# Layer 3 reoriented to produce a row of results, with a double-buffered result row stored to DRAM pair by pair

A Trainium2 kernel in raw Bass, reviewed for correctness before it was run.

## The reference

~~~python
import numpy as np
import jax
import jax.numpy as jnp
def _softmax(x, axis=-1):
    return jax.nn.softmax(x, axis=axis)
def _gelu(x):
    return jax.nn.gelu(x, approximate=True)
def _silu(x):
    return jax.nn.silu(x)
def _sigmoid(x):
    return jax.nn.sigmoid(x)
def _layernorm(x, axis=-1, eps=1e-05):
    m = jnp.mean(x, axis=axis, keepdims=True)
    v = jnp.var(x, axis=axis, keepdims=True)
    return (x - m) / jnp.sqrt(v + eps)
def _scatter_add(tgt, idx, src, axis=0):
    return tgt.at[idx].add(src)
def _segment_sum(src, seg, n):
    return jax.ops.segment_sum(src, seg, n)
kernel_name = 'mk_dlrm_tower_d1_rec_r8_e66ad3'
def setup_inputs(seed: int=0):
    np.random.seed(seed)
    _w = jnp.asarray
    def _rec_inputs():
        import jax
        import jax.numpy as jnp
        _tk = jax.random.key(seed)
        ids = jnp.stack([jax.random.randint(jax.random.fold_in(_tk, 200 + f), (2048,), 0, v, jnp.int32) for f, v in enumerate([12500, 1250, 1250, 1250, 1000, 1000, 1250, 12500, 12500, 125000, 12500, 1000, 1250, 1000, 12500, 12500, 1000, 1250, 1000, 12500, 1000, 1250, 1000, 1000, 12500, 1250])], axis=1)
        tbl_0 = 0.05 * jax.random.normal(jax.random.fold_in(_tk, 500 + 0), (12500, 128), jnp.float32)
        tbl_1 = 0.05 * jax.random.normal(jax.random.fold_in(_tk, 500 + 1), (1250, 128), jnp.float32)
        tbl_2 = 0.05 * jax.random.normal(jax.random.fold_in(_tk, 500 + 2), (1250, 128), jnp.float32)
        tbl_3 = 0.05 * jax.random.normal(jax.random.fold_in(_tk, 500 + 3), (1250, 128), jnp.float32)
        tbl_4 = 0.05 * jax.random.normal(jax.random.fold_in(_tk, 500 + 4), (1000, 128), jnp.float32)
        tbl_5 = 0.05 * jax.random.normal(jax.random.fold_in(_tk, 500 + 5), (1000, 128), jnp.float32)
        tbl_6 = 0.05 * jax.random.normal(jax.random.fold_in(_tk, 500 + 6), (1250, 128), jnp.float32)
        tbl_7 = 0.05 * jax.random.normal(jax.random.fold_in(_tk, 500 + 7), (12500, 128), jnp.float32)
        tbl_8 = 0.05 * jax.random.normal(jax.random.fold_in(_tk, 500 + 8), (12500, 128), jnp.float32)
        tbl_9 = 0.05 * jax.random.normal(jax.random.fold_in(_tk, 500 + 9), (125000, 128), jnp.float32)
        tbl_10 = 0.05 * jax.random.normal(jax.random.fold_in(_tk, 500 + 10), (12500, 128), jnp.float32)
        tbl_11 = 0.05 * jax.random.normal(jax.random.fold_in(_tk, 500 + 11), (1000, 128), jnp.float32)
        tbl_12 = 0.05 * jax.random.normal(jax.random.fold_in(_tk, 500 + 12), (1250, 128), jnp.float32)
        tbl_13 = 0.05 * jax.random.normal(jax.random.fold_in(_tk, 500 + 13), (1000, 128), jnp.float32)
        tbl_14 = 0.05 * jax.random.normal(jax.random.fold_in(_tk, 500 + 14), (12500, 128), jnp.float32)
        tbl_15 = 0.05 * jax.random.normal(jax.random.fold_in(_tk, 500 + 15), (12500, 128), jnp.float32)
        tbl_16 = 0.05 * jax.random.normal(jax.random.fold_in(_tk, 500 + 16), (1000, 128), jnp.float32)
        tbl_17 = 0.05 * jax.random.normal(jax.random.fold_in(_tk, 500 + 17), (1250, 128), jnp.float32)
        tbl_18 = 0.05 * jax.random.normal(jax.random.fold_in(_tk, 500 + 18), (1000, 128), jnp.float32)
        tbl_19 = 0.05 * jax.random.normal(jax.random.fold_in(_tk, 500 + 19), (12500, 128), jnp.float32)
        tbl_20 = 0.05 * jax.random.normal(jax.random.fold_in(_tk, 500 + 20), (1000, 128), jnp.float32)
        tbl_21 = 0.05 * jax.random.normal(jax.random.fold_in(_tk, 500 + 21), (1250, 128), jnp.float32)
        tbl_22 = 0.05 * jax.random.normal(jax.random.fold_in(_tk, 500 + 22), (1000, 128), jnp.float32)
        tbl_23 = 0.05 * jax.random.normal(jax.random.fold_in(_tk, 500 + 23), (1000, 128), jnp.float32)
        tbl_24 = 0.05 * jax.random.normal(jax.random.fold_in(_tk, 500 + 24), (12500, 128), jnp.float32)
        tbl_25 = 0.05 * jax.random.normal(jax.random.fold_in(_tk, 500 + 25), (1250, 128), jnp.float32)
        _rk = jax.random.fold_in(_tk, 7)
        r_dense_features = -0.000520686 + 1.00062 * jax.random.normal(jax.random.fold_in(_rk, 101), (2048, 128), jnp.float32)
        W_top1 = 0.0405887 * jax.random.normal(jax.random.fold_in(_tk, 801), (607, 512), jnp.float32)
        W_top2 = 0.0441942 * jax.random.normal(jax.random.fold_in(_tk, 802), (512, 256), jnp.float32)
        W_top3 = 0.0625 * jax.random.normal(jax.random.fold_in(_tk, 803), (256, 1), jnp.float32)
        b_top1 = jnp.zeros((512,), jnp.float32)
        b_top2 = jnp.zeros((256,), jnp.float32)
        return (r_dense_features, ids, tbl_0, tbl_1, tbl_2, tbl_3, tbl_4, tbl_5, tbl_6, tbl_7, tbl_8, tbl_9, tbl_10, tbl_11, tbl_12, tbl_13, tbl_14, tbl_15, tbl_16, tbl_17, tbl_18, tbl_19, tbl_20, tbl_21, tbl_22, tbl_23, tbl_24, tbl_25, W_top1, b_top1, W_top2, b_top2, W_top3)
    r_dense_features, ids, tbl_0, tbl_1, tbl_2, tbl_3, tbl_4, tbl_5, tbl_6, tbl_7, tbl_8, tbl_9, tbl_10, tbl_11, tbl_12, tbl_13, tbl_14, tbl_15, tbl_16, tbl_17, tbl_18, tbl_19, tbl_20, tbl_21, tbl_22, tbl_23, tbl_24, tbl_25, W_top1, b_top1, W_top2, b_top2, W_top3 = _rec_inputs()
    def _L0_rec_setup():
        import jax, jax.numpy as jnp
        import numpy as np
        F = 26
        B, D = (2048, 128)
        _IU0, _IU1 = np.triu_indices(F + 1, k=1)
        _IU0 = jnp.asarray(_IU0)
        _IU1 = jnp.asarray(_IU1)
        key = jax.random.key(seed)
        k1, k2 = jax.random.split(key)
        dense_features = jax.random.normal(k1, (B, D), dtype=jnp.float32)
        sparse_features = jax.random.normal(k2, (B, F, D), dtype=jnp.float32)
        return {'dense_features': dense_features, 'sparse_features': sparse_features}
    _L0_rec_all = _L0_rec_setup()
    _L0_rec_in = {k: v for k, v in _L0_rec_all.items() if k in ()}
    del _L0_rec_all
    return {'r_dense_features': r_dense_features, 'ids': ids, 'tbl_0': tbl_0, 'tbl_1': tbl_1, 'tbl_2': tbl_2, 'tbl_3': tbl_3, 'tbl_4': tbl_4, 'tbl_5': tbl_5, 'tbl_6': tbl_6, 'tbl_7': tbl_7, 'tbl_8': tbl_8, 'tbl_9': tbl_9, 'tbl_10': tbl_10, 'tbl_11': tbl_11, 'tbl_12': tbl_12, 'tbl_13': tbl_13, 'tbl_14': tbl_14, 'tbl_15': tbl_15, 'tbl_16': tbl_16, 'tbl_17': tbl_17, 'tbl_18': tbl_18, 'tbl_19': tbl_19, 'tbl_20': tbl_20, 'tbl_21': tbl_21, 'tbl_22': tbl_22, 'tbl_23': tbl_23, 'tbl_24': tbl_24, 'tbl_25': tbl_25, 'W_top1': W_top1, 'b_top1': b_top1, 'W_top2': W_top2, 'b_top2': b_top2, 'W_top3': W_top3}
def reference(r_dense_features, ids, tbl_0, tbl_1, tbl_2, tbl_3, tbl_4, tbl_5, tbl_6, tbl_7, tbl_8, tbl_9, tbl_10, tbl_11, tbl_12, tbl_13, tbl_14, tbl_15, tbl_16, tbl_17, tbl_18, tbl_19, tbl_20, tbl_21, tbl_22, tbl_23, tbl_24, tbl_25, W_top1, b_top1, W_top2, b_top2, W_top3):
    import jax
    import jax.numpy as jnp
    def _L0_rec_ref(dense_features, sparse_features):
        import jax, jax.numpy as jnp
        import numpy as np
        F = 26
        B, D = (2048, 128)
        _IU0, _IU1 = np.triu_indices(F + 1, k=1)
        _IU0 = jnp.asarray(_IU0)
        _IU1 = jnp.asarray(_IU1)
        combined = jnp.concatenate([dense_features[:, None, :], sparse_features], axis=1)
        interactions = jnp.einsum('bfd,bgd->bfg', combined, combined)
        interactions_flat = interactions[:, _IU0, _IU1]
        return jnp.concatenate([dense_features, interactions_flat], axis=1)
    e = jnp.stack([tbl_0[ids[:, 0]], tbl_1[ids[:, 1]], tbl_2[ids[:, 2]], tbl_3[ids[:, 3]], tbl_4[ids[:, 4]], tbl_5[ids[:, 5]], tbl_6[ids[:, 6]], tbl_7[ids[:, 7]], tbl_8[ids[:, 8]], tbl_9[ids[:, 9]], tbl_10[ids[:, 10]], tbl_11[ids[:, 11]], tbl_12[ids[:, 12]], tbl_13[ids[:, 13]], tbl_14[ids[:, 14]], tbl_15[ids[:, 15]], tbl_16[ids[:, 16]], tbl_17[ids[:, 17]], tbl_18[ids[:, 18]], tbl_19[ids[:, 19]], tbl_20[ids[:, 20]], tbl_21[ids[:, 21]], tbl_22[ids[:, 22]], tbl_23[ids[:, 23]], tbl_24[ids[:, 24]], tbl_25[ids[:, 25]]], axis=1)
    z = _L0_rec_ref(r_dense_features, e)
    z = z.reshape(z.shape[0], -1)
    h = jnp.concatenate([z, r_dense_features], axis=1)
    h = jnp.maximum(h @ W_top1 + b_top1, 0.0)
    h = jnp.maximum(h @ W_top2 + b_top2, 0.0)
    y = h @ W_top3
    return y
_drawn_inputs = setup_inputs
def setup_inputs(seed=0):
    import zlib
    import numpy as np
    out = dict(_drawn_inputs(seed))
    spreads = {'b_top1': (0.0, 0.1), 'b_top2': (0.0, 0.1)}
    factors = {}
    for name, (base, spread) in spreads.items():
        noise = np.random.default_rng([zlib.crc32(name.encode()), seed]).standard_normal(out[name].shape)
        drawn = base * np.exp(spread * noise) if base else spread * noise
        out[name] = jnp.asarray(drawn.astype(out[name].dtype))
    for name, factor in factors.items():
        out[name] = (out[name] * factor).astype(out[name].dtype)
    return out
~~~

## The kernel before

This version passed the check below.

~~~python
from contextlib import ExitStack
import concourse.bass as bass
from concourse import mybir
F32 = mybir.dt.float32
I32 = mybir.dt.int32
U32 = mybir.dt.uint32
F32R = mybir.dt.float32r
ALU = mybir.AluOpType
ACT = mybir.ActivationFunctionType
B, D, F = 2048, 128, 26
C = F + 1
T = 128
PAIR = 2 * T
NP = B // PAIR
N1, N2 = 512, 256
QUAD = 4
GS = T // 4
COLS = 2
EACH = 4 // COLS
WIDE = 128 // COLS
BLK = EACH * C
BLKC = EACH * F
GB = 8
NG = GS // GB
NH = NG // 2
RISE = WIDE * (COLS - 1) + BLK
HALF = C // 2
RPC = 9
KP = RPC * HALF
NCH = C * HALF // KP
M1, M2 = N1 // 128, N2 // 128
SEL = 9
VS = 1000
VC = -(-VS // 128)
VP = VS // VC
SPRAY = VP // 16 * 16
STAGES = 2 * BLKC * GS // (VC * D)
RING = 3
IDS_PARTS = -(-SEL // 2)
HELD = 4
FIRST = 3
PARTS = (0, 2, 5, SEL)
NGATHER = F - SEL
QUADS = [range(k, min(k + QUAD, NGATHER)) for k in range(0, NGATHER, QUAD)]
NQ = len(QUADS)
HIGH = -(1 << 12)
def feature_order(sizes):
    last = [n for n in range(F) if sizes[n] == VS][-SEL:]
    return [n for n in range(F) if n not in last] + last
def pair_rows():
    rows = [C * p + k for p in range(C - 1) for k in range(HALF)]
    return rows + list(range(HALF, 2 * HALF))
def selections(q, first, second):
    if first:
        starts = [0] + [FIRST + p * (SEL - FIRST) // (NQ - 1) for p in range(NQ)]
        return range(starts[q], starts[q + 1])
    start = 1 if second else 2
    q, n = q - start, NQ - start
    if q < 0:
        return range(0)
    return range(HELD + q * (SEL - HELD) // n, HELD + (q + 1) * (SEL - HELD) // n)
def place(k, first):
    return (k // 2, k % 2) if k < HELD and not first else (k % 2, 0)
def program(nc, x_t, ids, ids_t, tables, w_dense, w_pairs, b1, w2, b2, w3, out):
    ctx = ExitStack()
    with ctx:
        def sb(name, shape, dt=F32):
            return ctx.enter_context(nc.sbuf_tensor(name, shape, dt))
        def ps(name):
            return ctx.enter_context(nc.psum_tensor(name, [128, 512], F32))
        def sem(name):
            return ctx.enter_context(nc.semaphore(name))
        square = nc.dram_tensor("square", (C * F, PAIR), F32, kind="Internal").ap()
        ident = sb("ident", [128, 128])
        index = sb("index", [T, 2 * NP * F], I32)
        rows = [sb(f"rows{a}", [T, NGATHER, D]) for a in range(2)]
        feats = [sb(f"feats{a}", [D, GS, 4, C]) for a in range(2)]
        both_prods = sb("prods", [128, 2 * BLKC * GS])
        prods = [both_prods[:, a * BLKC * GS:(a + 1) * BLKC * GS].rearrange("p (c g) -> p c g", c=BLKC)
                 for a in range(2)]
        piece = [both_prods[:, k * VC * D:(k + 1) * VC * D].rearrange("p (c d) -> p c d", c=VC)
                 for k in range(STAGES)]
        pairs = sb("pairs", [KP, NCH, PAIR])
        ids_all = [sb(f"ids_all{b}", [128, SEL, PAIR], I32) for b in range(2)]
        row_of = sb("row_of", [128, VC], I32)
        onehot = [sb(f"onehot{k}", [128, VC, PAIR], F32R) for k in range(RING)]
        high = [sb(f"high{k}", [128, VC, D], F32R) for k in range(SEL)]
        low = [sb(f"low{k}", [128, VC, D], F32R) for k in range(SEL)]
        dense = sb("dense", [D, B])
        h1 = sb("h1", [128, M1, PAIR])
        h2 = sb("h2", [128, M2, PAIR])
        wdense = sb("wdense", [D, N1])
        wagain = h1.rearrange("p m s -> p (m s)")[:, 0:N1]
        wpairs = sb("wpairs", [KP, NCH, N1])
        w2s = sb("w2s", [128, M1, N2])
        w3s = sb("w3s", [128, M2])
        b1s = sb("b1s", [128, M1])
        b2s = sb("b2s", [128, M2])
        y = sb("y", [T, B // T])
        p_turn = [ps(f"p_turn{k}") for k in range(2)]
        p_pair = ctx.enter_context(nc.psum_tensor("p_gram", [128, 2, 512], F32))
        p_gram = [p_pair[:, k, :] for k in range(2)]
        masked = p_pair.rearrange("p b (c d) -> p (b c) d", d=D)
        p_sel = [ps(f"p_sel{k}") for k in range(2)]
        p_mlp = ps("p_mlp")
        p_rows = ps("p_rows")
        def bank1(m, tail):
            return (p_turn + p_sel)[m] if tail else p_mlp
        def bank2(m, tail):
            return p_gram[m] if tail else p_mlp
        s_zero = sem("s_zero")
        s_ident = sem("s_ident")
        s_row_of = sem("s_row_of")
        s_rows_kept = sem("s_rows_kept")
        s_dense = sem("s_dense")
        s_weights = sem("s_weights")
        s_wdense = sem("s_wdense")
        s_table = [sem(f"s_table{k}") for k in range(SEL)]
        s_masked = sem("s_masked")
        s_high = sem("s_high")
        s_low = sem("s_low")
        s_index = sem("s_index")
        s_rows = [[sem(f"s_rows{a}_{q}") for q in range(NQ)] for a in range(2)]
        s_turned = sem("s_turned")
        s_feats = sem("s_feats")
        s_fdense = sem("s_fdense")
        s_ids_all = [sem(f"s_ids_all{b}") for b in range(2)]
        s_first_ids = [sem(f"s_first_ids{n}") for n in range(len(PARTS) - 2)] + [s_ids_all[0]]
        s_onehot = sem("s_onehot")
        s_sel = sem("s_sel")
        s_fsel = sem("s_fsel")
        s_gram = sem("s_gram")
        s_prods = sem("s_prods")
        s_stored = [sem(f"s_stored{a}") for a in range(2)]
        s_pairs = sem("s_pairs")
        s_last = [sem(f"s_last{c}") for c in range(NCH)]
        s_h1 = sem("s_h1")
        s_h1r = sem("s_h1r")
        s_h2 = sem("s_h2")
        s_h2r = sem("s_h2r")
        s_y = sem("s_y")
        s_yr = sem("s_yr")
        s_out = sem("s_out")
        s_passed = sem("s_passed")
        def store_quarter(queue, a, js):
            for j in js:
                dst = square.rearrange("(f g) s -> f g s", g=F)
                lo = a * T + j * GS
                at, part = WIDE * (j // EACH) + C * (j % EACH), F * (j % EACH)
                queue.dma_start(dst[:, :, lo:lo + GS], prods[a][at:at + C, part:part + F, :]).then_inc(s_stored[a], 16)
        def load_chunks(queue, tiles, chunks):
            at, n = tiles[0] * T, len(tiles) * T
            for c in chunks:
                done = s_last[min(c, NCH - 1)] if tiles == (1,) else s_pairs
                k = min(RPC, C - 1 - c * RPC)
                if c < NCH:
                    src = bass.AP(square.tensor, C * RPC * c * PAIR + at,
                                  [[C * PAIR, k], [PAIR, HALF], [1, n]])
                    queue.dma_start(pairs[0:k * HALF, c, at:at + n], src).then_inc(done, 16)
                else:
                    src = bass.AP(square.tensor, HALF * PAIR + at, [[PAIR, HALF], [1, n]])
                    queue.dma_start(pairs[KP - HALF:KP, NCH - 1, at:at + n], src).then_inc(done, 16)
        block = ctx.enter_context(nc.Block())
        @block.sync
        def _(sp):
            def load_ids_all(i, b):
                src = ids_t[bass.ds(i, 1), :].to_broadcast([128, SEL * PAIR])
                sp.dma_start(ids_all[b].rearrange("p k s -> p (k s)"), src).then_inc(s_ids_all[b], 16)
            def load_first_ids(n):
                ks = slice(PARTS[n], PARTS[n + 1])
                src = ids_t[0:1, ks.start * PAIR:ks.stop * PAIR].to_broadcast([128, (ks.stop - ks.start) * PAIR])
                sp.dma_start(ids_all[0][:, ks, :].rearrange("p k s -> p (k s)"), src)\
                  .then_inc(s_first_ids[n], 16)
            def load_ids_part(i, b, p):
                ks = slice(2 * p, min(2 * p + 2, SEL))
                seen = (4, 6, 8, 9, 10)[p]
                sp.wait_ge(s_onehot, SEL * (i - 2) + seen)
                sp.sem_inc(s_passed, 1)
                src = ids_t[bass.ds(i, 1), ks.start * PAIR:ks.stop * PAIR].to_broadcast([128, (ks.stop - ks.start) * PAIR])
                sp.dma_start(ids_all[b][:, ks, :].rearrange("p k s -> p (k s)"), src).then_inc(s_ids_all[b], 16)
            def load_weights():
                sp.dma_start(wdense[:, :], w_dense[0, :, :]).then_inc(s_weights, 16)
                sp.dma_start(wagain, w_dense[1, :, :]).then_inc(s_weights, 16)
                sp.dma_start(wpairs[:, :, :], w_pairs.rearrange("c p n -> p c n")).then_inc(s_weights, 16)
                sp.dma_start(w2s[:, :, :], w2.rearrange("(k p) n -> p k n", p=128)).then_inc(s_weights, 16)
                sp.dma_start(w3s[:, :], w3).then_inc(s_weights, 16)
                sp.dma_start(b1s[:, :], b1).then_inc(s_weights, 16)
                sp.dma_start(b2s[:, :], b2).then_inc(s_weights, 16)
            sp.dma_start(index[:, :], ids).then_inc(s_index, 16)
            load_first_ids(0)
            for k in range(SEL):
                t = tables[F - 1 - k].rearrange("(p c) d -> p c d", c=VC)
                raw = piece[k % STAGES]
                if k >= STAGES:
                    sp.wait_ge(s_low, k - STAGES + 1)
                for p in (slice(0, SPRAY), slice(SPRAY, VP)):
                    sp.dma_start(raw[p, :, :], t[p, :, :]).then_inc(s_table[k], 16)
                if k < 2:
                    load_first_ids(k + 1)
                if k == 4:
                    load_ids_all(1, 1)
                if k == 1:
                    sp.dma_start(dense[:, 0:PAIR], x_t[:, 0:PAIR]).then_inc(s_dense, 16)
            def store(i, a, first=False, js=range(4)):
                sp.wait_ge(s_prods, (2 * i + a + 1) * NG)
                sp.sem_inc(s_passed, 1)
                if a == 0 and not first:
                    sp.wait_ge(s_pairs, 64 * i)
                store_quarter(sp, a, js)
            def read_back(i, tiles, first=False, chunks=range(NCH + 1)):
                for a in tiles:
                    sp.wait_ge(s_stored[a], 64 * i + 64)
                    sp.sem_inc(s_passed, 1)
                if not first:
                    sp.wait_ge(s_h1, M1 * i)
                load_chunks(sp, tiles, chunks)
            def pair(i, b, first=False, second=False, last=False, late=False):
                more = not (last or late)
                if not first:
                    store(i - 1, 1, first=second)
                if more and not first:
                    load_ids_part(i + 2, b, 0)
                if not first:
                    read_back(i - 1, (0, 1), first=second)
                for p in range(not first, IDS_PARTS - 1) if more else ():
                    load_ids_part(i + 2, b, p)
                if first:
                    sp.dma_start(dense[:, PAIR:B], x_t[:, PAIR:B]).then_inc(s_dense, 16)
                store(i, 0, first=first)
                if more:
                    load_ids_part(i + 2, b, IDS_PARTS - 1)
                if first:
                    load_weights()
                if last:
                    read_back(i, (0,))
            pair(0, 0, first=True)
            pair(1, 1, second=True)
            with sp.Fori(1, NP // 2 - 1) as h:
                for b in range(2):
                    pair(2 * h + b, b)
            pair(NP - 2, 0, late=True)
            pair(NP - 1, 1, last=True)
            store(NP - 1, 1, js=(0, 1))
            read_back(NP - 1, (1,), chunks=(0, 1))
            sp.wait_ge(s_yr, NP + 1)
            sp.dma_start(out, y[:, :]).then_inc(s_out, 16)
            sp.wait_ge(s_out, 16)
        @block.gpsimd
        def _(pool):
            def pair(i, first=False):
                for a in range(2):
                    for q, quad in enumerate(QUADS):
                        if not first:
                            pool.wait_ge(s_turned, NQ * (2 * i - 2 + a) + q + 1)
                            pool.sem_inc(s_passed, 1)
                        for f in quad:
                            pool.indirect_dma_start(
                                out=rows[a][:, f, :], out_offset=None, in_=tables[f],
                                in_offset=bass.IndirectOffsetOnAxis(
                                    ap=index[:, (2 * i + a) * F + f:(2 * i + a) * F + f + 1].bitcast(U32), axis=0),
                            ).then_inc(s_rows[a][q], 16)
            pool.iota(row_of[:, :], pattern=[[1, VC]], base=0, channel_multiplier=VC).then_inc(s_row_of, 1)
            pool.wait_ge(s_zero, 1)
            pool.affine_select(out=ident[:, :], in_=ident[:, :], compare_op=ALU.not_equal, fill=1.0,
                               base=0, pattern=[[-1, 128]], channel_multiplier=1).then_inc(s_ident, 1)
            pool.wait_ge(s_index, 16)
            pair(0, first=True)
            for i in range(1, NP):
                pair(i)
        @block.tensor
        def _(pe):
            def turn(i, a, q, first=False):
                n = NQ * (2 * i + a) + q
                quad = QUADS[q]
                pe.wait_ge(s_rows[a][q], 16 * len(quad) * (i + 1))
                if not (first and a == 0 and q < 2):
                    pe.wait_ge(s_feats, n - 1)
                for k, f in enumerate(quad):
                    mm = pe.transpose(p_turn[(NQ * a + q) % 2][:, k * T:k * T + T], rows[a][:, f, :],
                                      ident[:, :])
                mm.then_inc(s_turned, 1)
            def select(i, k, first=False, second=False):
                n = SEL * i + k
                pe.wait_ge(s_onehot, n + 1)
                if first or second:
                    pe.wait_ge(s_high, k + 1)
                    pe.wait_ge(s_low, k + 1)
                if first and k >= 2 or k > HELD:
                    pe.wait_ge(s_fsel, n - 1)
                elif not first and k == 0:
                    pe.wait_ge(s_fsel, n)
                elif not first and k == HELD:
                    pe.wait_ge(s_fsel, n - 2)
                bank, half = place(k, first)
                for c in range(VC):
                    hot = onehot[k % RING][0:VP, c, :]
                    for part in (high, low):
                        mm = pe.matmul(p_sel[bank][:, half * PAIR:half * PAIR + PAIR], part[k][0:VP, c, :], hot,
                                       start=(c == 0 and part is high),
                                       stop=(c == VC - 1 and part is low))
                mm.then_inc(s_sel, 1)
            def gram(i, a, banks):
                t = 2 * i + a
                if 0 in banks:
                    pe.wait_ge(s_feats, NQ * (t + 1))
                    pe.wait_ge(s_fsel, SEL * (i + 1))
                    pe.wait_ge(s_fdense, t + 1)
                for b in banks:
                    n = NG * t + b
                    if not (isinstance(n, int) and n < 2):
                        pe.wait_ge(s_prods, n - 1)
                    for k in range(GB):
                        for tile in range(COLS):
                            js = slice(EACH * tile, EACH * tile + EACH)
                            group = feats[a][:, GB * b + k, js, :].rearrange("d j f -> d (j f)")
                            mm = pe.matmul(p_gram[b % 2][WIDE * tile:WIDE * tile + BLK, BLKC * k:BLKC * k + BLKC], group,
                                           feats[a][:, GB * b + k, js, 1:C], start=True, stop=True)
                    mm.then_inc(s_gram, 1)
            def layer1(i, m, first=False):
                if m >= 1:
                    pe.wait_ge(s_h1r, M1 * i + m)
                elif not first:
                    pe.wait_ge(s_yr, i)
                cols = slice(128 * m, 128 * m + 128)
                pe.matmul(bank1(m, False)[:, 0:PAIR], wdense[:, cols], dense[:, bass.ds(i * PAIR, PAIR)],
                          start=True, stop=False)
                if m == 0:
                    pe.wait_ge(s_pairs, 64 * (i + 1))
                for c in range(NCH):
                    mm = pe.matmul(bank1(m, False)[:, 0:PAIR], wpairs[:, c, cols], pairs[:, c, :],
                                   start=False, stop=(c == NCH - 1))
                mm.then_inc(s_h1, 1)
            def layer1_dense(tile):
                for m in range(M1):
                    pe.matmul(bank1(m, True)[:, 0:T], wdense[:, 128 * m:128 * m + 128],
                              dense[:, tile * T:tile * T + T], start=True, stop=False)
            def layer1_pairs(own, last=False):
                for c in range(NCH):
                    if last:
                        pe.wait_ge(s_last[c], 32 if c == NCH - 1 else 16)
                    elif c == 0:
                        pe.wait_ge(s_pairs, 64 * NP)
                    for m in range(M1):
                        mm = pe.matmul(bank1(m, True)[:, 0:T], wpairs[:, c, 128 * m:128 * m + 128],
                                       pairs[:, c, own], start=False, stop=(c == NCH - 1))
                        if c == NCH - 1:
                            mm.then_inc(s_h1, 1)
            def layer2(u, own, blocks=range(M2), tail=False):
                if not tail:
                    pe.wait_ge(s_h1r, M1 * (u + 1))
                for m in blocks:
                    if not tail and m >= 1:
                        pe.wait_ge(s_h2r, M2 * u + m)
                    for k in range(M1):
                        if tail and m == 0:
                            pe.wait_ge(s_h1r, M1 * u + k + 1)
                        mm = pe.matmul(bank2(m, tail)[:, 0:own.stop - own.start],
                                       w2s[:, k, 128 * m:128 * m + 128], h1[:, k, own],
                                       start=(k == 0), stop=(k == M1 - 1))
                    mm.then_inc(s_h2, 1)
            def layer3(u, own):
                for a in range(own.start // T, own.stop // T):
                    for k in range(M2):
                        if a == own.start // T and (k == 0 or own.stop - own.start == T):
                            pe.wait_ge(s_h2r, M2 * u + (k + 1 if own.stop - own.start == T else M2))
                        mm = pe.matmul(p_mlp[:, a:a + 1], h2[:, k, a * T:a * T + T], w3s[:, k:k + 1],
                                       start=(k == 0), stop=(k == M2 - 1))
                mm.then_inc(s_y, 1)
            both = slice(0, PAIR)
            def pair(i, first=False, second=False, last=False):
                if second:
                    gram(0, 1, range(NG))
                for q in range(NQ):
                    if first:
                        for k in selections(q, first, second):
                            select(i, k, first, second)
                    turn(i, 0, q, first)
                    if q < 2 and not (first or second):
                        gram(i - 1, 1, range(NH * q, NH * q + NH))
                    for k in selections(q, first, second) if not first else ():
                        select(i, k, first, second)
                if second:
                    pe.wait_ge(s_weights, 112)
                    pe.wait_ge(s_wdense, 1)
                    pe.wait_ge(s_dense, 32)
                for q in range(NQ):
                    turn(i, 1, q, first)
                    if q < 2:
                        for m in range(2 * q, 2 * q + 2):
                            if not first:
                                layer1(i - 1, m, first=second)
                            gram(i, 0, range(NH * m // 2, NH * (m + 1) // 2))
                            if m % 2 == 0 and not (first or last):
                                select(i + 1, q)
                    if first and q < HELD:
                        select(1, q, second=True)
                    if q in (2, 3) and not first:
                        layer2(i - 1, both, (q - 2,))
                        if not last:
                            select(i + 1, q)
                    if q == NQ - 1 and not (first or last):
                        layer3(i - 1, both)
            pe.wait_ge(s_ident, 1)
            pair(0, first=True)
            pair(1, second=True)
            with pe.Fori(2, NP - 1) as i:
                pair(i)
            pair(NP - 1, last=True)
            gram(NP - 1, 1, range(NG))
            layer1_dense(2 * (NP - 1))
            layer3(NP - 2, both)
            layer1_pairs(slice(0, T))
            pe.wait_ge(s_prods, 2 * NP * NG)
            layer2(NP - 1, slice(0, T), tail=True)
            layer1_dense(2 * NP - 1)
            pe.wait_ge(s_yr, NP - 1)
            layer3(NP - 1, slice(0, T))
            layer1_pairs(slice(T, PAIR), last=True)
            layer2(NP, slice(T, PAIR), tail=True)
            pe.wait_ge(s_yr, NP)
            layer3(NP, slice(T, PAIR))
        @block.scalar
        def _(act):
            def keep(i, a, q, first=False):
                quad = QUADS[q]
                act.wait_ge(s_turned, NQ * (2 * i + a) + q + 1)
                dst = feats[a][:, :, :, 1 + quad[0]:1 + quad[-1] + 1].rearrange("d g j f -> d f j g")
                src = p_turn[(NQ * a + q) % 2][:, 0:len(quad) * T].rearrange("d (f j g) -> d f j g", j=4, g=GS)
                nc.scalar.activation(dst, src, ACT.Copy).then_inc(s_feats, 1)
            def high_bits(k):
                act.wait_ge(s_masked, k + 1)
                nc.scalar.activation(high[k][0:VP, :, :], masked[0:VP, :, :], ACT.Copy).then_inc(s_high, 1)
            def keep_dense(i, a):
                src = dense[:, bass.ds((2 * i + a) * T, T)].rearrange("d (j g) -> d j g", j=4)
                nc.scalar.activation(feats[a][:, :, :, 0].rearrange("d g j -> d j g"), src,
                                     ACT.Copy).then_inc(s_fdense, 1)
            def keep_selected(i, k, first=False):
                f = C - 1 - k
                if k == 0 and not first:
                    act.wait_ge(s_gram, NG * 2 * i)
                act.wait_ge(s_sel, SEL * i + k + 1)
                bank, half = place(k, first)
                for a in range(2):
                    at = half * PAIR + a * T
                    src = p_sel[bank][:, at:at + T].rearrange("d (j g) -> d j g", j=4)
                    ins = nc.scalar.activation(feats[a][:, :, :, f].rearrange("d g j -> d j g"), src, ACT.Copy)
                ins.then_inc(s_fsel, 1)
            def keep_prods(i, a, banks, first=False):
                t = 2 * i + a
                if first:
                    act.wait_ge(s_low, SEL)
                if banks[0] == 0 and not first:
                    act.wait_ge(s_stored[a], 64 * i)
                for b in banks:
                    act.wait_ge(s_gram, NG * t + b + 1)
                    src = p_gram[b % 2][0:RISE, 0:GB * BLKC].rearrange("p (g c) -> p c g", g=GB)
                    nc.scalar.activation(prods[a][0:RISE, :, GB * b:GB * b + GB], src, ACT.Copy)\
                      .then_inc(s_prods, 1)
            def pair(i, first=False, second=False):
                if not first:
                    act.wait_ge(s_gram, NG * (2 * i - 1))
                keep_dense(i, 0)
                if second:
                    keep_prods(0, 1, range(NG), first=True)
                for q in range(NQ):
                    if first:
                        for k in selections(q, first, second):
                            if k + 2 < SEL:
                                high_bits(k + 2)
                            keep_selected(i, k, first)
                    keep(i, 0, q, first)
                    if not (first or second) and q < 2:
                        keep_prods(i - 1, 1, range(NH * q, NH * q + NH))
                    if not first and q == (0 if second else 1):
                        for k in range(HELD // 2):
                            keep_selected(i, k)
                    if not first and q == (1 if second else 2):
                        for k in range(HELD // 2, HELD):
                            keep_selected(i, k)
                    for k in selections(q, first, second) if not first else ():
                        keep_selected(i, k, first)
                keep_dense(i, 1)
                for q in range(NQ):
                    keep(i, 1, q, first)
                    if q < 2:
                        keep_prods(i, 0, range(NH * q, NH * q + NH), first=first)
            for k in range(2):
                high_bits(k)
            act.wait_ge(s_dense, 16)
            pair(0, first=True)
            act.wait_ge(s_dense, 32)
            pair(1, second=True)
            with act.Fori(2, NP) as i:
                pair(i)
            keep_prods(NP - 1, 1, range(NG))
            act.wait_ge(s_prods, 2 * NP * NG)
            store_quarter(act, 1, (2, 3))
            act.wait_ge(s_stored[1], 64 * NP)
            load_chunks(act, (1,), (2, 3))
        @block.vector
        def _(dve):
            def split_high(k):
                dve.wait_ge(s_table[k], 32)
                if k > 0:
                    dve.wait_ge(s_low, k)
                raw = piece[k % STAGES]
                nc.vector.tensor_scalar(masked[0:VP, :, :].bitcast(I32), raw[0:VP, :, :].bitcast(I32),
                                        HIGH, None, ALU.bitwise_and).then_inc(s_masked, 1)
            def split_low(k):
                dve.wait_ge(s_masked, k + 1)
                dve.wait_ge(s_high, k + 1)
                raw = piece[k % STAGES]
                nc.vector.tensor_tensor(low[k][0:VP, :, :], raw[0:VP, :, :], masked[0:VP, :, :],
                                        ALU.subtract).then_inc(s_low, 1)
            def make_onehot(i, b, k, first=False):
                if first and k in PARTS:
                    dve.wait_ge(s_first_ids[PARTS.index(k)], 16)
                elif k == 0:
                    dve.wait_ge(s_ids_all[b], 16 + 16 * IDS_PARTS * (i // 2) if isinstance(i, int)
                                else 8 * IDS_PARTS * (i - b) + 16)
                if k >= RING:
                    dve.wait_ge(s_sel, SEL * i + k - RING + 1)
                elif k == 0 and not first:
                    dve.wait_ge(s_sel, SEL * i)
                at = ids_all[b][:, k, :]
                at = bass.AP(at.tensor, at.offset, [list(at.ap[0]), [0, VC], [1, PAIR]])
                of = p_rows[:, 0:VC].bitcast(I32)
                of = bass.AP(of.tensor, of.offset, [list(of.ap[0]), [1, VC], [0, PAIR]])
                nc.vector.tensor_tensor(onehot[k % RING][:, :, :], at, of, ALU.is_equal).then_inc(s_onehot, 1)
            def relu1(u, own, m, tail=False):
                dve.wait_ge(s_h1, M1 * u + m + 1)
                nc.vector.tensor_scalar(h1[:, m, own], bank1(m, tail)[:, 0:own.stop - own.start],
                                        b1s[:, m:m + 1], 0.0, ALU.add, ALU.max).then_inc(s_h1r, 1)
            def relu2(u, own, m, tail=False):
                dve.wait_ge(s_h2, M2 * u + m + 1)
                nc.vector.tensor_scalar(h2[:, m, own], bank2(m, tail)[:, 0:own.stop - own.start],
                                        b2s[:, m:m + 1], 0.0, ALU.add, ALU.max).then_inc(s_h2r, 1)
            def result(u, tile, own):
                own = slice(own.start // T, own.stop // T)
                dve.wait_ge(s_y, u + 1)
                nc.vector.tensor_copy(y[:, bass.ds(tile, own.stop - own.start)], p_mlp[:, own])\
                         .then_inc(s_yr, 1)
            nc.vector.memset(ident[:, :], 0.0).then_inc(s_zero, 1)
            dve.wait_ge(s_row_of, 1)
            nc.vector.tensor_copy(p_rows[:, 0:VC].bitcast(I32), row_of[:, :]).then_inc(s_rows_kept, 1)
            dve.wait_ge(s_rows_kept, 1)
            make_onehot(0, 0, 0, first=True)
            for k in range(SEL):
                split_high(k)
                if k + 1 < SEL:
                    make_onehot(0, 0, k + 1, first=True)
                split_low(k)
            def pair(i, b, second=False, last=False):
                own = slice(0, PAIR)
                for k in range(HELD, SEL):
                    make_onehot(i, b, k)
                if not last:
                    make_onehot(i + 1, 1 - b, 0)
                if second:
                    dve.wait_ge(s_weights, 112)
                    nc.vector.tensor_tensor(wdense[:, :], wdense[:, :], wagain, ALU.add)\
                             .then_inc(s_wdense, 1)
                for m in range(M1):
                    relu1(i - 1, own, m)
                    if m % 2 == 1 and not last:
                        make_onehot(i + 1, 1 - b, m // 2 + 1)
                for m in range(M2):
                    relu2(i - 1, own, m)
                    if m == 0 and not last:
                        make_onehot(i + 1, 1 - b, HELD - 1)
                result(i - 1, 2 * (i - 1), own)
            for k in range(HELD):
                make_onehot(1, 1, k)
            pair(1, 1, second=True)
            with dve.Fori(1, NP // 2 - 1) as h:
                for b in range(2):
                    pair(2 * h + b, b)
            pair(NP - 2, 0)
            pair(NP - 1, 1, last=True)
            for a in range(2):
                own = slice(a * T, a * T + T)
                for m in range(M1):
                    relu1(NP - 1 + a, own, m, tail=True)
                for m in range(M2):
                    relu2(NP - 1 + a, own, m, tail=True)
                result(NP - 1 + a, 2 * (NP - 1) + a, own)
def kernel(**inputs):
    import numpy as np
    import concourse.bacc as bacc
    from concourse.bass_utils import run_bass_kernel_spmd
    w1 = np.asarray(inputs["W_top1"])
    order = feature_order([inputs[f"tbl_{n}"].shape[0] for n in range(F)])
    place = [0] + [1 + n for n in order]
    f, g = np.triu_indices(C, k=1)
    row_of = {(int(p), int(q)): D + n for n, (p, q) in enumerate(zip(f, g))}
    rows = [row_of[tuple(sorted((place[r // F], place[r % F + 1])))] for r in pair_rows()]
    ids = np.asarray(inputs["ids"])[:, order]
    arrays = {
        "in_x_t": np.ascontiguousarray(np.asarray(inputs["r_dense_features"]).T),
        "in_ids": np.ascontiguousarray(ids.reshape(2 * NP, T, F).transpose(1, 0, 2).reshape(T, 2 * NP * F)),
        "in_ids_t": np.ascontiguousarray(ids.T[:F - 1 - SEL:-1].reshape(SEL, NP, PAIR).transpose(1, 0, 2)
                                         .reshape(NP, SEL * PAIR)),
        "in_w_dense": np.ascontiguousarray(np.stack([w1[0:D], w1[D + len(f):]])),
        "in_w_pairs": np.ascontiguousarray(w1[rows].reshape(NCH, KP, N1)),
        "in_b1": np.ascontiguousarray(np.asarray(inputs["b_top1"]).reshape(M1, 128).T),
        "in_w2": np.ascontiguousarray(inputs["W_top2"]),
        "in_b2": np.ascontiguousarray(np.asarray(inputs["b_top2"]).reshape(M2, 128).T),
        "in_w3": np.ascontiguousarray(np.asarray(inputs["W_top3"]).reshape(M2, 128).T),
    }
    for n in range(F):
        arrays[f"in_table_{n}"] = np.ascontiguousarray(inputs[f"tbl_{order[n]}"])
    nc = bacc.Bacc("TRN2", target_bir_lowering=False, num_devices=1)
    ap = {k: nc.dram_tensor(k, a.shape, mybir.dt.from_np(a.dtype), kind="ExternalInput").ap()
          for k, a in arrays.items()}
    out = nc.dram_tensor("out_y", (T, B // T), F32, kind="ExternalOutput").ap()
    program(nc, ap["in_x_t"], ap["in_ids"], ap["in_ids_t"], [ap[f"in_table_{n}"] for n in range(F)],
            ap["in_w_dense"], ap["in_w_pairs"], ap["in_b1"], ap["in_w2"], ap["in_b2"], ap["in_w3"],
            out)
    r = run_bass_kernel_spmd(nc, [arrays], core_ids=[0])
    return np.ascontiguousarray(r.results[0]["out_y"].T).reshape(B, 1)
~~~

## The change

The last layer now holds the `w3s` column as the stationary operand and streams `h2` through it. One matmul per `k` then yields a `[1, 256]` row for a whole pair, in place of one single-column matmul per tile and `k`. The result row `y` shrinks to two halves of 256 values. Each pair's half is sent to DRAM from the sync queue while later pairs compute, and `s_out` tells VectorE when a half may be overwritten. Output becomes `(1, B)`, so the host only reshapes it.

~~~diff
--- before.py
+++ after.py
@@ -95,9 +95,9 @@
         w2s = sb("w2s", [128, M1, N2])
         w3s = sb("w3s", [128, M2])
         b1s = sb("b1s", [128, M1])
         b2s = sb("b2s", [128, M2])
-        y = sb("y", [T, B // T])
+        y = sb("y", [1, 2 * PAIR])
         p_turn = [ps(f"p_turn{k}") for k in range(2)]
         p_pair = ctx.enter_context(nc.psum_tensor("p_gram", [128, 2, 512], F32))
         p_gram = [p_pair[:, k, :] for k in range(2)]
         masked = p_pair.rearrange("p b (c d) -> p (b c) d", d=D)
@@ -213,12 +213,18 @@
                     sp.sem_inc(s_passed, 1)
                 if not first:
                     sp.wait_ge(s_h1, M1 * i)
                 load_chunks(sp, tiles, chunks)
+            def store_y(u, half):
+                sp.wait_ge(s_yr, u + 1)
+                sp.sem_inc(s_passed, 1)
+                sp.dma_start(out[:, bass.ds(u * PAIR, PAIR)], y[:, half * PAIR:half * PAIR + PAIR]).then_inc(s_out, 16)
             def pair(i, b, first=False, second=False, last=False, late=False):
                 more = not (last or late)
                 if not first:
                     store(i - 1, 1, first=second)
+                if not (first or second):
+                    store_y(i - 2, b)
                 if more and not first:
                     load_ids_part(i + 2, b, 0)
                 if not first:
                     read_back(i - 1, (0, 1), first=second)
@@ -241,11 +247,13 @@
             pair(NP - 2, 0, late=True)
             pair(NP - 1, 1, last=True)
             store(NP - 1, 1, js=(0, 1))
             read_back(NP - 1, (1,), chunks=(0, 1))
+            store_y(NP - 2, NP % 2)
             sp.wait_ge(s_yr, NP + 1)
-            sp.dma_start(out, y[:, :]).then_inc(s_out, 16)
-            sp.wait_ge(s_out, 16)
+            last = (NP - 1) % 2 * PAIR
+            sp.dma_start(out[:, B - PAIR:B], y[:, last:last + PAIR]).then_inc(s_out, 16)
+            sp.wait_ge(s_out, 16 * NP)
         @block.gpsimd
         def _(pool):
             def pair(i, first=False):
                 for a in range(2):
@@ -358,14 +366,13 @@
                                        w2s[:, k, 128 * m:128 * m + 128], h1[:, k, own],
                                        start=(k == 0), stop=(k == M1 - 1))
                     mm.then_inc(s_h2, 1)
             def layer3(u, own):
-                for a in range(own.start // T, own.stop // T):
-                    for k in range(M2):
-                        if a == own.start // T and (k == 0 or own.stop - own.start == T):
-                            pe.wait_ge(s_h2r, M2 * u + (k + 1 if own.stop - own.start == T else M2))
-                        mm = pe.matmul(p_mlp[:, a:a + 1], h2[:, k, a * T:a * T + T], w3s[:, k:k + 1],
-                                       start=(k == 0), stop=(k == M2 - 1))
+                for k in range(M2):
+                    if k == 0 or own.stop - own.start == T:
+                        pe.wait_ge(s_h2r, M2 * u + (k + 1 if own.stop - own.start == T else M2))
+                    mm = pe.matmul(p_mlp[0:1, own], w3s[:, k:k + 1], h2[:, k, own],
+                                   start=(k == 0), stop=(k == M2 - 1))
                 mm.then_inc(s_y, 1)
             both = slice(0, PAIR)
             def pair(i, first=False, second=False, last=False):
                 if second:
@@ -534,12 +541,13 @@
             def relu2(u, own, m, tail=False):
                 dve.wait_ge(s_h2, M2 * u + m + 1)
                 nc.vector.tensor_scalar(h2[:, m, own], bank2(m, tail)[:, 0:own.stop - own.start],
                                         b2s[:, m:m + 1], 0.0, ALU.add, ALU.max).then_inc(s_h2r, 1)
-            def result(u, tile, own):
-                own = slice(own.start // T, own.stop // T)
+            def result(u, half, own, early=False):
+                if not early:
+                    dve.wait_ge(s_out, 16 * u - 16 if not isinstance(u, int) or u < NP - 1 else 16 * NP - 32)
                 dve.wait_ge(s_y, u + 1)
-                nc.vector.tensor_copy(y[:, bass.ds(tile, own.stop - own.start)], p_mlp[:, own])\
+                nc.vector.tensor_copy(y[:, half * PAIR + own.start:half * PAIR + own.stop], p_mlp[0:1, own])\
                          .then_inc(s_yr, 1)
             nc.vector.memset(ident[:, :], 0.0).then_inc(s_zero, 1)
             dve.wait_ge(s_row_of, 1)
             nc.vector.tensor_copy(p_rows[:, 0:VC].bitcast(I32), row_of[:, :]).then_inc(s_rows_kept, 1)
@@ -567,9 +575,9 @@
                 for m in range(M2):
                     relu2(i - 1, own, m)
                     if m == 0 and not last:
                         make_onehot(i + 1, 1 - b, HELD - 1)
-                result(i - 1, 2 * (i - 1), own)
+                result(i - 1, 1 - b, own, early=second)
             for k in range(HELD):
                 make_onehot(1, 1, k)
             pair(1, 1, second=True)
             with dve.Fori(1, NP // 2 - 1) as h:
@@ -582,9 +590,9 @@
                 for m in range(M1):
                     relu1(NP - 1 + a, own, m, tail=True)
                 for m in range(M2):
                     relu2(NP - 1 + a, own, m, tail=True)
-                result(NP - 1 + a, 2 * (NP - 1) + a, own)
+                result(NP - 1 + a, (NP - 1) % 2, own)
 def kernel(**inputs):
     import numpy as np
     import concourse.bacc as bacc
     from concourse.bass_utils import run_bass_kernel_spmd
@@ -611,10 +619,10 @@
         arrays[f"in_table_{n}"] = np.ascontiguousarray(inputs[f"tbl_{order[n]}"])
     nc = bacc.Bacc("TRN2", target_bir_lowering=False, num_devices=1)
     ap = {k: nc.dram_tensor(k, a.shape, mybir.dt.from_np(a.dtype), kind="ExternalInput").ap()
           for k, a in arrays.items()}
-    out = nc.dram_tensor("out_y", (T, B // T), F32, kind="ExternalOutput").ap()
+    out = nc.dram_tensor("out_y", (1, B), F32, kind="ExternalOutput").ap()
     program(nc, ap["in_x_t"], ap["in_ids"], ap["in_ids_t"], [ap[f"in_table_{n}"] for n in range(F)],
             ap["in_w_dense"], ap["in_w_pairs"], ap["in_b1"], ap["in_w2"], ap["in_b2"], ap["in_w3"],
             out)
     r = run_bass_kernel_spmd(nc, [arrays], core_ids=[0])
-    return np.ascontiguousarray(r.results[0]["out_y"].T).reshape(B, 1)
+    return np.ascontiguousarray(r.results[0]["out_y"]).reshape(B, 1)
~~~

## The check

The check is the build for the chip, then a run in the instruction-level simulator with its race detector on. The run must end, and the outputs must be finite and agree with the reference within bounds. The ways it can end:

A. it passes
B. a data race: two accesses to the same memory (SBUF, PSUM or DRAM) that nothing orders, a PSUM bank conflict among them
C. a semaphore race: a wait that different increments can meet, or an increment or clear that is not ordered with a wait and can change what the wait sees
D. deadlock or hang: instructions wait on each other for ever, whether the build finds the cycle, the simulator stops, or the run times out
E. NaN or inf turns up in an output or on the way
F. wrong values: finite, but they differ from the reference by more than the check allows
G. a read of memory that was never written or still holds another tile's data, or an access out of bounds
H. the build refuses the kernel: no space, an operand or instruction that the hardware rules do not allow, or a check of the builder such as low-precision accumulation
I. the chip stops the program with an error

## The review, before the run

Constants: NP = 8, PAIR = 256, M2 = 2. The Fori loops on sync and vector cover pairs 2 to 5; pairs 0, 1, 6 and 7 are unrolled.

**Layer 3 shape and values.** `pe.matmul(p_mlp[0:1, own], w3s[:, k:k+1], h2[:, k, own], ...)` has K = 128, M = 1, N = 256 or 128, inside one bank. `start` is on `k == 0`, and both matmuls cover the same columns. Column j of pair u is sample 256u + j, which matches `reshape(B, 1)`. Safe.

**PSUM bank `p_mlp`.** layer3(u) waits for `s_h2r` at 2u + 2, so both relu2 reads are finished. The next layer1 waits for `s_yr`. In the tail, `pe.wait_ge(s_yr, NP - 1)` and `pe.wait_ge(s_yr, NP)` keep each layer3 behind the previous copy. The second `start` clears only written-bits, and the first half has been read by then. Safe.

**Halves of `y`.** `result(i - 1, 1 - b)` writes half u % 2. `store_y(i - 2, b)` and `store_y(NP - 2, NP % 2)` read the same half. The tail writes 256:384 and 384:512, and the last store reads 256:512. Indices are right.

**Counts.** `s_yr` reaches 9. Stores are u = 0..5 in pairs 2..7, u = 6 after the loop, then the last one: eight stores, 128, matching `16 * NP`. result(u) reuses the half of u − 2, whose store is number u − 1, so 16u − 16 is the right total. For u = 7 and 8 the total is 96, stores 0..5. The dynamic wait at u = 1 is for zero and is harmless.

**Deadlock.** store_y(i − 2) needs result(i − 2), at the end of VectorE's pair i − 1. That needs store i − 4, which sync issued in pair i − 2. The preceding `store(i - 1, 1)` already needs PE to be in pair i. There is no cycle.

**`s_out`, the least trusted place.** Every store increments this one semaphore, and VectorE waits on intermediate totals. For an intermediate total to name a particular store, store u must be known complete before store u + 1 is issued.

- store_y(u + 1) waits only for `s_yr >= u + 2`, that is, result(u + 1).
- result(u + 1) itself waited for `s_out >= 16u`, which covers stores 0..u − 1.
- Sync never waits on `s_out` until the very end, so no wait on `s_out` says that store u has landed.

First instance: result(2) waits for `s_out >= 16`, meaning store 0. Store 1 is issued in sync's pair 3 after result(1), whose wait was for 0. As far as `s_out` shows, stores 0 and 1 can both be in flight, and sixteen increments can come from store 1 or from a mixture.

The same happens at 32, 48, 64 and 80, and at 96 with store 6. Only the closing wait for 128 is a sum over everything.

Sharing the sync queue gives no cover to the wait on `s_out`. The Trainium skill's page on DMA bandwidth and descriptors says that completion is not FIFO per issuing engine, and asks for one semaphore per in-flight slot.

The older code keeps this discipline. `s_table[k]`, `s_first_ids` and `s_last[c]` are separate semaphores. `s_pairs`, `s_stored` and `s_ids_all` receive a new batch only after a chain through the previous batch's wait. `s_out` has no such chain. In simulated time store 0 very likely finishes long before, so the values would be right, but an order-based detector does not credit elapsed time.

**Remaining doubt.** The detector may treat increments from one hardware queue as ordered, in which case everything else here holds. It may also report the `y` overwrite as a data race rather than the ambiguous wait.

Two semaphores, one per half, would close it: result(u + 2) must pass its wait before the next store of that half can be issued.

Chances: A 20%, B 8%, C 66%, D 2%, E 0.5%, F 1%, G 0.5%, H 1.5%, I 0.5%.
Forecast: C.

## The result

The version failed with a semaphore race.

~~~text
SemaphoreRace: DVE (I-3738) waits for semaphore $154 s_out >= 16, which can be met by SP (I-176) (incremented it to 16) and also by SP (I-272) (incremented it to 32): on hardware the wait may pass after either.
~~~

## The repair

A later version passed the same check. Against the failing version:

~~~diff
--- before.py
+++ after.py
@@ -140,7 +140,7 @@
         s_h2r = sem("s_h2r")
         s_y = sem("s_y")
         s_yr = sem("s_yr")
-        s_out = sem("s_out")
+        s_out = [sem(f"s_out{half}") for half in range(2)]
         s_passed = sem("s_passed")
         def store_quarter(queue, a, js):
             for j in js:
@@ -217,7 +217,7 @@
             def store_y(u, half):
                 sp.wait_ge(s_yr, u + 1)
                 sp.sem_inc(s_passed, 1)
-                sp.dma_start(out[:, bass.ds(u * PAIR, PAIR)], y[:, half * PAIR:half * PAIR + PAIR]).then_inc(s_out, 16)
+                sp.dma_start(out[:, bass.ds(u * PAIR, PAIR)], y[:, half * PAIR:half * PAIR + PAIR]).then_inc(s_out[half], 16)
             def pair(i, b, first=False, second=False, last=False, late=False):
                 more = not (last or late)
                 if not first:
@@ -251,8 +251,9 @@
             store_y(NP - 2, NP % 2)
             sp.wait_ge(s_yr, NP + 1)
             last = (NP - 1) % 2 * PAIR
-            sp.dma_start(out[:, B - PAIR:B], y[:, last:last + PAIR]).then_inc(s_out, 16)
-            sp.wait_ge(s_out, 16 * NP)
+            sp.dma_start(out[:, B - PAIR:B], y[:, last:last + PAIR]).then_inc(s_out[(NP - 1) % 2], 16)
+            for half in range(2):
+                sp.wait_ge(s_out[half], 8 * NP)
         @block.gpsimd
         def _(pool):
             def pair(i, first=False):
@@ -542,9 +543,9 @@
                 dve.wait_ge(s_h2, M2 * u + m + 1)
                 nc.vector.tensor_scalar(h2[:, m, own], bank2(m, tail)[:, 0:own.stop - own.start],
                                         b2s[:, m:m + 1], 0.0, ALU.add, ALU.max).then_inc(s_h2r, 1)
-            def result(u, half, own, early=False):
-                if not early:
-                    dve.wait_ge(s_out, 16 * u - 16 if not isinstance(u, int) or u < NP - 1 else 16 * NP - 32)
+            def result(u, half, own, stored=None):
+                if stored is not None:
+                    dve.wait_ge(s_out[half], 16 * stored)
                 dve.wait_ge(s_y, u + 1)
                 nc.vector.tensor_copy(y[:, half * PAIR + own.start:half * PAIR + own.stop], p_mlp[0:1, own])\
                          .then_inc(s_yr, 1)
@@ -558,7 +559,8 @@
                 if k + 1 < SEL:
                     make_onehot(0, 0, k + 1, first=True)
                 split_low(k)
-            def pair(i, b, second=False, last=False):
+            def pair(h, b, second=False, last=False, stored=True):
+                i = 2 * h + b
                 own = slice(0, PAIR)
                 for k in range(HELD, SEL):
                     make_onehot(i, b, k)
@@ -576,22 +578,24 @@
                     relu2(i - 1, own, m)
                     if m == 0 and not last:
                         make_onehot(i + 1, 1 - b, HELD - 1)
-                result(i - 1, 1 - b, own, early=second)
+                result(i - 1, 1 - b, own, h - 1 + b if stored else None)
             for k in range(HELD):
                 make_onehot(1, 1, k)
-            pair(1, 1, second=True)
-            with dve.Fori(1, NP // 2 - 1) as h:
+            pair(0, 1, second=True, stored=False)
+            pair(1, 0, stored=False)
+            pair(1, 1)
+            with dve.Fori(2, NP // 2 - 1) as h:
                 for b in range(2):
-                    pair(2 * h + b, b)
-            pair(NP - 2, 0)
-            pair(NP - 1, 1, last=True)
+                    pair(h, b)
+            pair(NP // 2 - 1, 0)
+            pair(NP // 2 - 1, 1, last=True)
             for a in range(2):
                 own = slice(a * T, a * T + T)
                 for m in range(M1):
                     relu1(NP - 1 + a, own, m, tail=True)
                 for m in range(M2):
                     relu2(NP - 1 + a, own, m, tail=True)
-                result(NP - 1 + a, (NP - 1) % 2, own)
+                result(NP - 1 + a, (NP - 1) % 2, own, (NP - 1) // 2)
 def kernel(**inputs):
     import numpy as np
     import concourse.bacc as bacc
~~~

## Which parts matter

Each of these was run through the same check:

- only the part of the repair at lines 561 to 561 (from `def pair(i, b, second=False, last=False):`) of the failing version: deadlocked ("DeadlockException: Deadlock detected! / simulate(): machine quiescent with 22 timeline(s) still parked — deadlock: /   core 0 I-129: parked on SemWait { wait: SyncWait { sync_type: semaphore, id: 137, ant_name: Some("s_onehot"), wait_mode: sem_ge_imm, wait_value: Some(15), wait_reg: None }, receive_overhead_ns: 0 }")

## Why

**The fault.** All eight output stores increment one semaphore, through `.then_inc(s_out, 16)` in `store_y` and again in the last store. VectorE waits on running totals of it, with `dve.wait_ge(s_out, 16 * u - 16 ...)` in `result`. A wait for a running total names the stores it counts only if those stores are known to be complete before any later store is issued.

No wait on `s_out` gives that order. `store_y(u, half)` waits only for `sp.wait_ge(s_yr, u + 1)`, which says that `result(u)` has written its half. `result(u)` has itself waited only for stores 0 to u − 2. The sync engine does not wait on `s_out` until `sp.wait_ge(s_out, 16 * NP)` at the end. So, as far as `s_out` shows, store u − 1 can still be in flight when store u is issued.

**The message, counted out.**
- A wait for 16 means 16u − 16 = 16, so u = 2. That is `result(2)`, called from VectorE's pair 3, which is b = 1 of the first loop trip. It is about to overwrite half 0 of `y`, which store 0 reads.
- The increment to 16 is store 0, from `store_y(0, 0)` in sync's pair 2. The increment to 32 is store 1, from `store_y(1, 1)` in sync's pair 3.
- The wait directly in front of store 1 is for `s_yr >= 2`, and no earlier wait of sync names `s_out`. `result(1)` had a wait for 0, which holds back nothing. Either can therefore satisfy `>= 16` when VectorE waits.

The later totals have the same form. The message names the first.

**What removes it.** The cure is the split into `s_out = [sem(f"s_out{half}") for half in range(2)]`, with the matching increments in `store_y` and the last store, the wait `dve.wait_ge(s_out[half], 16 * stored)`, and the two final waits for `8 * NP` = 64, four stores per half.

Each semaphore now has a chain. The next store of a half waits for the `result` that refilled it, and that `result` waited for every earlier store of the half. At most one batch per semaphore is outstanding at any wait. This orders the overwrite of `y` behind the right store, so it is a real cure and not merely a silenced check.

**The counts.** `result(i - 1)` uses half 1 − b with i = 2h + b. The earlier stores of that half number h − 1 + b, which is the argument passed. In the tail, u = 7 and 8 write half 1 after stores 1, 3 and 5, so `(NP - 1) // 2` = 3 is right.

**What is bookkeeping.** `def pair(h, b, ...)` with `i = 2 * h + b`, and the rewritten calls, serve to express that count inside the loop and to leave out the wait where a half has no earlier store. The run with the signature change alone deadlocked. With the old call `pair(1, 1, second=True)`, i becomes 3.

- By then VectorE has made 9 + 4 = 13 one-hots. Its next instruction is `make_onehot(3, 1, 4)`, which waits for `s_sel` at 27 + 4 − 3 + 1 = 29.
- PE has finished 13 selects. Its next one, `select(1, 4)`, waits for `s_onehot >= 14`.

VectorE waits for PE and PE for VectorE. The printed wait for 15 fits sync's `load_ids_part(3, 1, 1)`, 9 + 6, stuck behind that cycle. The deadlock is a broken caller and says nothing about the `s_out` race.

**Not settled.** No run shows the semaphore split alone. The old signature could carry the loop wait as 8i + 8b − 16 on `s_out[half]`; not run. Nor is it shown that peeling pairs 2 and 3 out of the loop was needed: it drops pair 2's wait for zero, and the failing run's message does not name the wait for zero that it had.

## On a chip

Harm is not shown: taken alone, the wait for 16 could pass on increments from store 1 while store 0 is still reading half 0 of `y`, but before `result(2)` PE has waited for `s_pairs` loads that sync issued on the same queue behind both stores. This rests on the code and on the Trainium skill's page "DMA: Bandwidth & Descriptors", which says that DMAs of one issuing engine need not complete in order and that two in flight on one semaphore can satisfy a wait early. No chip run is shown.

## The review in hindsight

The review was right in both letter and place. The deciding step was to ask what must hold for an intermediate total to mean something: "store u must be known complete before store u + 1 is issued". It then looked for a line that provides this and found that `store_y(u + 1)` waits only for `s_yr`, and that sync "never waits on `s_out` until the very end".

Its first instance, `result(2)` waiting for 16, which store 0 or store 1 could meet, is the one the tool reported, with the same wait value of 16. Checking the totals first and finding them right did not end the inquiry, which is what mattered: the sums were correct and only the identity of the increments was open.

It also weighed the overwrite of `y` as a data race and put it lower; the checker reported the ambiguous wait. The proposed two semaphores, one per half, are the core of the repair that passed.

## What to carry to other kernels

When a buffer becomes double-buffered and is drained by DMA, do not stop at checking that the wait total counts the right number of earlier DMAs. Ask whether the next DMA on that semaphore can be issued before the awaited ones are known complete; if it can, and the waiting engine has no other proof that their increments have landed, the wait is ambiguous, and sharing a queue is not by itself such proof. With one semaphore per buffer half, check that the half's next store depends on the refill, and that the refill waited for all of that half's earlier stores. When a helper's arguments change meaning for such a fix, move every caller with it: here the signature alone deadlocked.
